# A change to a kernel

A Trainium2 kernel in raw Bass. Each change is traced through the code before it is run; then its result is given, and at the end why.

## The inputs

From the reference program:

~~~python
kernel_name = 'mk_perceiver_d2_seqx_r8_442a14'
~~~

The reference program's inputs, by name, type and shape:

~~~text
x: float32 [64, 32, 512]
ctx_4096: float32 [64, 257, 512]
L0_xattn_Wq: float32 [1536, 512]
L0_xattn_Wk: float32 [384, 512]
L0_xattn_Wv: float32 [384, 512]
L0_xattn_Wo: float32 [512, 1536]
L0_attn_wq: float32 [512, 512]
L0_attn_wk: float32 [512, 128]
L0_attn_wv: float32 [512, 128]
L0_attn_wo: float32 [512, 512]
L0_ffn_weight: float32 [512, 512]
L0_ffn_bias: float32 [512]
L0_ffn_lora_A: float32 [3, 16, 512]
L0_ffn_lora_B: float32 [3, 512, 16]
L0_ffn_lora_start_indices: int32 [4]
L1_xattn_conv_w: float32 [1, 2, 7]
L1_xattn_bn_gamma: float32 [1]
L1_xattn_bn_beta: float32 [1]
L1_attn_w_qkv: float32 [768, 512]
L1_attn_b_qkv: float32 [768]
L1_attn_w_o: float32 [512, 256]
L1_attn_b_o: float32 [512]
L1_ffn_W: float32 [512, 512]
L1_ffn_mask: bool [512, 512]
~~~

## The kernel

This version passes the check below. Parts that the changes do not touch are left out, as marked.

~~~python
from contextlib import ExitStack
import numpy as np
import concourse.bass as bass
from concourse import mybir
F32 = mybir.dt.float32
I32 = mybir.dt.int32
U8 = mybir.dt.uint8
ALU = mybir.AluOpType
ACT = mybir.ActivationFunctionType
AX = mybir.AxisListType
P = 128
B, L, D = 64, 32, 512
CTX = 257
DC = D // P
TB = P // L
NT = B // TB
EPS = 1e-5
KVH, G, HD = 4, 4, 96
KW = KVH * HD
NKT = KW // P
S = CTX + L
TAIL = L + 1
PAIR = 2 * TAIL
TAIL_LOADS = 2 + 2 * TB
XSCALE = 1.0 / float(np.sqrt(np.float32(HD)))
TOPK = 20
GONE = -3.0e38
VH = KW // 2
V_FILLS = ((1, 6), (7, 5), (3, 4), (2,))
# ... lines 30 to 36 stand in the diff
AQ, AKV = AKVH * AG * AD, AKVH * AD
QKH = AKVH * (AG + 1)
ASCALE = 0.25
NLR, BIAS_ROW = 48, 64
EARLY_LOADS, LATE_LOADS = 7, 11
TAPS = 7
EH, EW = 8, 256
def wait(eng, sem, value):
    if not isinstance(value, int) or value > 0:
        eng.wait_ge(sem, value)
def build_program(nc, a):
    ctx = ExitStack()
    with ctx:
        def sb(name, shape, dt=F32):
            return ctx.enter_context(nc.sbuf_tensor(name, shape, dt))
        def sem(name):
            return ctx.enter_context(nc.semaphore(name))
        X = sb("X", [P, NT * D])
        mask = sb("mask", [P, DC, B * L], U8)
        ident = sb("ident", [P, P])
        neghalf = sb("neghalf", [P, 1])
        early = {k: sb(k, shape) for k, shape in (
            ("w_qkv", [P, DC, AQ + 2 * AKV]), ("w_o", [P, AG, D]), ("w_ffn", [P, DC, D]), ("loraA", [P, DC, NLR]),
            ("cos", [P, AD]), ("sin", [P, AD]),
            ("causal", [P, L]),
            ("block16", [P, 4]),
            ("jmask", [P, TB]),
            ("adapter", [NLR, B]),
            ("band", [P, 2, 3 * P]))}
        early_in = sem("early_in")
        square_in = sem("square_in")
        n1 = norm_sems(sem, "n1")
        qkv_filled = sem("l0_qkv_filled")
        ps = ctx.enter_context(nc.psum_tensor("psLane", [P, LANES, 1024], F32))
        def x_tile(t):
            return X[:, bass.ts(t, D)]
        phase_a(nc, a, X, mask, ident, neghalf, x_tile, ps, early, early_in, square_in, n1, qkv_filled)
        phase_rest(nc, a, X, mask, ident, neghalf, x_tile, ps, early, early_in, square_in, n1, qkv_filled)
def phase_a(nc, a, X, mask, ident, neghalf, x_tile, ps, early, early_in, square_in, n1, qkv_filled):
    ctx = ExitStack()
    with ctx:
        def sb(name, shape, dt=F32):
            return ctx.enter_context(nc.sbuf_tensor(name, shape, dt))
        def sem(name):
            return ctx.enter_context(nc.semaphore(name))
        WqT = sb("WqT", [P, DC, NKT * G * P])
        WkT = sb("WkT", [P, DC, KW])
        WvT = sb("WvT", [P, DC, KW])
        WoT = sb("WoT", [P, NKT * G, D])
        clast = sb("clast", [P, DC, B])
        hid = sb("hid", [P, TB, DC, CTX])
        xn = sb("xn", [P, D])
        xnT = sb("xnT", [P, DC, P])
        QT = sb("QT", [HD, KVH, TB, G * L])
        KT = sb("KT", [P, 2, KVH, S])
        V = sb("V", [P, 2, 2, KW])
        spare = [early[k][:].rearrange("p c n -> p (c n)") for k in ("w_ffn", "w_o")]
        vweights = spare[0][:, 0:8 * VH].rearrange("p (i c n) -> p i c n", i=4, c=2)
        vproducts = spare[1][:, 0:7 * VH].rearrange("p (i n) -> p i n", i=7)
        vsums = [spare[i // 2][:, (8 - i // 2) * VH + 2 * P * (i % 2):][:, 0:2 * P].rearrange("p (c n) -> p c n", c=2)
                 for i in range(4)]
        spare_k = early["w_qkv"][:].rearrange("p c n -> p (c n)")
        kweights = spare_k[:, 0:8 * P].rearrange("p (i c n) -> p i c n", i=4, c=2)
        kproducts = spare_k[:, 8 * P:15 * P].rearrange("p (i n) -> p i n", i=7)
        KTtail = spare_k[:, 15 * P:15 * P + KVH * TAILS].rearrange("p (g n) -> p g n", g=KVH)
        xnK = spare_k[:, 15 * P + KVH * TAILS:15 * P + (KVH + DC) * TAILS].rearrange("p (c j n) -> p c j n", c=DC, j=TB)
        Vlat = sb("Vlat", [P, KW])
        Vtail = sb("Vtail", [PAIR, TB, 2, 2 * HD])
        probs = sb("probs", [P, KVH, S])
        probsT = sb("probsT", [P, 2, 2, P])
        probsTail = sb("probsTail", [PAIR, 2, P])
        tails = sb("tails", [P, 2, 2, TAIL])
        unit = sb("unit", [P, 2])
        O = sb("O", [P, KW])
        OT = sb("OT", [P, NKT, G, TB, L])
# ... lines 112 to 146 left out
        wk_in = sem("wk_in")
# ... lines 148 to 155 left out
        kv_evac = sem("kv_evac")
        vweight_step = sem("vweight_step")
        kweight_step = sem("kweight_step")
# ... lines 159 to 161 left out
        vsum_step = sem("vsum_step")
# ... lines 163 to 181 left out
        def kv(t, n):
            if isinstance(t, int) and t == 0 and n < 7:
                return 1 + n
            if isinstance(t, int) and t == -1 and n > 28:
                return 8 + n - 29
            return 6 + 34 * t + n
        def kv_bank(t, n):
            return (kv(t, n) if isinstance(t, int) else n) % 2
# ... lines 190 to 193 left out
        def m_ot(t, j):
            return 6 * t + 1 + j if j < TB - 1 else 6 * (t + 1) - 1 - (1 if isinstance(t, int) and t == NT - 1 else 0)
        def m_proj(t):
            return m_ot(t, TB - 1) + 1
        def m_xt(t):
            return 6 * (t - 1) + 4 if not (isinstance(t, int) and t == 0) else 0
# ... lines 200 to 206 left out
        def _(sp):
# ... lines 208 to 227 left out
            sp.wait_ge(vlast_out, 16)
            def load_tail(t):
                wait(sp, av_done, 16 * t)
                vlast = vlast_dram[bass.ts(t, TB), :].rearrange("(a j) (h n) -> a j h n", a=1, h=2)
                for odd in range(2):
                    at, cols = TAIL * odd, slice(HD * odd, HD * odd + HD)
                    sp.dma_start(Vtail[at:at + 1, :, :, cols], vlast[:, :, :, cols]).then_inc(vtail_in, 16)
                wait(sp, kv_evac, kv(t - 1, 28) + 1)
                for j in range(TB):
                    vlat = Vlat[L * j:L * j + L, :].rearrange("p (h n) -> p h n", h=2)
                    for odd in range(2):
                        at, cols = TAIL * odd + 1, slice(HD * odd, HD * odd + HD)
                        sp.dma_start(Vtail[at:at + L, j, :, cols], vlat[:, :, cols]).then_inc(vtail_in, 16)
            load_tail(0)
            for j in range(2, TB):
                sp.dma_start(hid[:, j, :, 0:CTX], a["ctxT"][j]).then_inc(ctx_in[j], 16)
            sp.dma_start(x_v[:, 1:2], a["x"][:, 1:2]).then_inc(x1_in, 16)
            sp.dma_start(WoT[:], a["WoT"]).then_inc(wo_in, 16)
            sp.dma_start(x_v[:, 2:NT], a["x"][:, 2:NT]).then_inc(x_in, 16)
            def body(t, first, last):
                if last:
                    for k, name in (("loraA", "loraA"),
                                    ("cos", "cos"), ("sin", "sin"), ("causal", "causal"), ("block16", "block16"),
                                    ("jmask", "jmask")):
                        sp.dma_start(early[k][:], a[name]).then_inc(early_in, 16)
                    sp.wait_ge(kt_ready, B)
                    sp.dma_start(early["w_qkv"][:], a["w_qkv0"]).then_inc(early_in, 16)
                    sp.wait_ge(kv_filled, kv(NT - 1, 27) + 1)
                    sp.wait_ge(v_ready, 4 * B)
                    for k, name in (("w_o", "w_o0"), ("w_ffn", "w_ffn0")):
                        sp.dma_start(early[k][:], a[name]).then_inc(square_in, 16)
                    return
                for j in range(TB):
                    sp.wait_ge(kv_filled, kv(t, 7 * j + 6) + 1)
                    sp.wait_ge(topk_step, 8 * (TB * t + j) + 2)
                    sp.dma_start(hid[:, j, :, 0:CTX], a["ctxT"][TB * (t + 1) + j]).then_inc(ctx_in[j], 16)
                load_tail(t + 1)
            over_tiles(sp, body)
        @block.gpsimd
        def _(pool):
            pool.memset(neghalf[:], -0.5).then_inc(zero_done, 1)
            pool.memset(top_last[:], GONE).then_inc(zero_done, 1)
            pool.memset(Vtail[:], 0.0).then_inc(zero_done, 1)
            pool.memset(unit[:], 1.0).then_inc(zero_done, 1)
            pool.wait_ge(zero_done, 4)
            def rstd_of(t):
                wait(pool, xn_ready, t)
                pool.wait_ge(veps_ready, t + 1)
                pool.tensor_tensor(rstd[:], veps[:], neghalf[:], ALU.pow).then_inc(rstd_ready, 1)
            def next_rstd():
                pool.wait_ge(xn_ready, NT)
                norm_rstd(pool, n1, 0, 0, small0, neghalf)
            def gather_tails(t, j, h):
                b = TB * t + j
                pool.wait_ge(exp_done, 4 * b + 2 * h + 2)
                wait(pool, pt_filled, 4 * b + 2 * h - 2)
                own = probs[:, 2 * h:2 * h + 2, 2 * P:S]
                pool.tensor_tensor(tails[:, h], own, unit[:].unsqueeze(2).to_broadcast([P, 2, TAIL]), ALU.mult).then_inc(tails_ready, 1)
            def combine_weights():
                block = lambda k, n: WvT[:, 2 * k:2 * k + 2, VH * n:VH * n + VH]
                for c in range(DC):
                    pool.wait_ge(wv_in[c], 16)
                pool.tensor_tensor(vweights[:, 0], block(0, 1), block(0, 0), ALU.subtract).then_inc(vweight_step, 1)
                pool.tensor_tensor(vweights[:, 2], block(1, 1), block(0, 1), ALU.subtract).then_inc(vweight_step, 1)
                pool.wait_ge(vweight_step, 2)
                pool.tensor_tensor(vweights[:, 1], block(1, 1), vweights[:, 0], ALU.subtract).then_inc(vweight_step, 1)
                pool.wait_ge(vweight_step, 3)
                pool.tensor_tensor(vweights[:, 3], vweights[:, 1], block(1, 0), ALU.subtract).then_inc(vweight_step, 1)
            def combine_k_weights():
                block = lambda k, n: WkT[:, 2 * k:2 * k + 2, P * n:P * n + P]
                pool.wait_ge(wk_in, 16)
                pool.tensor_tensor(kweights[:, 0], block(0, 1), block(0, 0), ALU.subtract).then_inc(kweight_step, 1)
                pool.tensor_tensor(kweights[:, 2], block(1, 1), block(0, 1), ALU.subtract).then_inc(kweight_step, 1)
                pool.wait_ge(kweight_step, 2)
# ... lines 302 to 319 stand in the diff
                pool.wait_ge(kpost_step, 3 * b + 2)
                pool.tensor_tensor(w4, w2, k_product(5), ALU.add).then_inc(kpost_step, 1)
                pool.tensor_tensor(k_block(j, 1, 1), w3, k_product(5), ALU.add).then_inc(k_ready, 1)
            def k_third(t, j):
                b = TB * t + j
                pool.tensor_tensor(k_block(j, 1, 0), w3, k_product(4), ALU.subtract).then_inc(k_ready, 1)
                pool.wait_ge(kpost_step, 3 * b + 3)
                pool.tensor_tensor(k_block(j, 0, 1), w4, k_product(3), ALU.add).then_inc(k_ready, 1)
            def sum_rows(t, j):
                b = TB * t + j
                rows = lambda s, k: hid[:, j, 2 * k:2 * k + 2, P * s:P * s + P]
                pool.wait_ge(ctx_in[j], 16 * (t + 1))
                before = (t, 7 * j - 1) if j else (t - 1, 27)
                if not (isinstance(t, int) and (t, j) == (0, 0)):
                    pool.wait_ge(kv_filled, kv(*before) + 1)
                pool.tensor_tensor(vsums[0], rows(1, 0), rows(1, 1), ALU.add).then_inc(vsum_step, 1)
                pool.tensor_tensor(vsums[2], rows(0, 0), rows(1, 0), ALU.subtract).then_inc(vsum_step, 1)
                pool.wait_ge(vsum_step, 4 * b + 2)
                pool.tensor_tensor(vsums[1], vsums[0], rows(0, 0), ALU.subtract).then_inc(vsum_step, 1)
                pool.wait_ge(vsum_step, 4 * b + 3)
                pool.tensor_tensor(vsums[3], rows(0, 1), vsums[1], ALU.subtract).then_inc(vsum_step, 1)
            at = {n: 2 * f + i for f, fill in enumerate(V_FILLS) for i, n in enumerate(fill)}
            product = lambda n: vproducts[:, at[n], :]
            u2, u3, u4 = product(6), product(7), product(6)
            def v_block(j, s, n):
                return V[:, j % 2, s, VH * n:VH * n + VH]
            def add_first(t, j):
                b = TB * t + j
                pool.wait_ge(kv_evac, kv(t, 7 * j + 3) + 1)
                pool.tensor_tensor(u2, product(1), product(6), ALU.add).then_inc(vpost_step, 1)
                pool.wait_ge(kv_evac, kv(t, 7 * j + 4) + 1)
                pool.wait_ge(vpost_step, 3 * b + 1)
                pool.tensor_tensor(u3, u2, product(7), ALU.add).then_inc(vpost_step, 1)
                pool.wait_ge(vpost_step, 3 * b + 2)
                pool.tensor_tensor(u4, u2, product(5), ALU.add).then_inc(vpost_step, 1)
                wait(pool, av_done, 4 * b - 4)
                pool.tensor_tensor(v_block(j, 1, 1), u3, product(5), ALU.add).then_inc(v_ready, 1)
            def add_second(t, j):
                b = TB * t + j
                pool.wait_ge(kv_evac, kv(t, 7 * j + 5) + 1)
                pool.wait_ge(vpost_step, 3 * b + 3)
                pool.tensor_tensor(v_block(j, 0, 1), u4, product(3), ALU.add).then_inc(v_ready, 1)
                pool.tensor_tensor(v_block(j, 1, 0), u3, product(4), ALU.subtract).then_inc(v_ready, 1)
                pool.wait_ge(kv_evac, kv(t, 7 * j + 6) + 1)
                pool.tensor_tensor(v_block(j, 0, 0), product(1), product(2), ALU.add).then_inc(v_ready, 1)
            def body(t, first, last):
                k_first(t, 0)
                k_second(t, 0)
                k_third(t, 0)
                add_first(t, 0)
                add_second(t, 0)
# ... lines 371 to 386 stand in the diff
                        if not last:
                            sum_rows(t + 1, 0)
                        gather_tails(t, j, 1)
            rstd_of(0)
            combine_weights()
            sum_rows(0, 0)
            combine_k_weights()
            over_tiles(pool, body)
        @block.tensor
        def _(pe):
            def next_bank(t, n):
                wait(pe, kv_evac, kv(t, n) - 1)
                return psKV[:, kv_bank(t, n), :]
            def xt(t):
                pe.wait_ge(xn_ready, t + 1)
                wait(pe, m_evac, m_xt(t))
                for c in range(DC):
                    mm = pe.transpose(psM[:, P * c:P * c + P], xn[:, P * c:P * c + P], ident[:])
                mm.then_inc(m_filled, 1)
            def v_latents(t):
                out = next_bank(t - 1, 28)
                pe.wait_ge(m_evac, m_xt(t) + 1)
                for c in range(DC):
                    mm = pe.matmul(out[:, 0:KW], xnT[:, c, :], WvT[:, c, :], start=(c == 0), stop=(c == DC - 1))
                mm.then_inc(kv_filled, 1)
            def q(t, k):
                out = next_bank(t - 1, kv_q(k))
                for r in range(G):
                    for c in range(DC):
                        w = P * (G * k + r)
                        mm = pe.matmul(out[:, P * r:P * r + P], WqT[:, c, w:w + P], xnT[:, c, :],
                                       start=(c == 0), stop=(c == DC - 1))
                mm.then_inc(kv_filled, 1)
            def k_product(out, j, n):
                columns = lambda s, k: lambda c: hid[:, j, 2 * k + c, P * s:P * s + P]
                summed = lambda i: lambda c: vsums[i][:, c, :]
                block = lambda k, n: lambda c: WkT[:, 2 * k + c, P * n:P * n + P]
                combined = lambda i: lambda c: kweights[:, i, c, :]
                left, right = {1: (block(0, 0), columns(0, 0)), 2: (block(1, 0), columns(0, 1)), 3: (block(1, 1), summed(3)),
                               4: (combined(3), columns(1, 1)), 5: (combined(0), summed(0)), 6: (combined(1), summed(1)),
                               7: (combined(2), summed(2))}[n]
                for c in range(2):
                    mm = pe.matmul(out, left(c), right(c), start=(c == 0), stop=(c == 1))
                return mm
            def k_part(t, j, k):
                out = next_bank(t, 7 * j + k)
# ... lines 433 to 444 stand in the diff
                        pe.wait_ge(vsum_step, sums_made + 4)
                    mm = k_product(out[:, P * i:P * i + P], j, n)
                mm.then_inc(kv_filled, 1)
            def k_tail(t, f):
                out = next_bank(t - 1, kv_tail(f))
                pe.wait_ge(m_evac, m_xt(t) + 1)
                for i, k in enumerate(TAIL_FILLS[f]):
                    for c in range(DC):
                        mm = pe.matmul(out[:, TAILS * i:TAILS * i + TAILS], WkT[:, c, P * k:P * k + P],
                                       xnK[:, c].rearrange("p j n -> p (j n)"), start=(c == 0), stop=(c == DC - 1))
                mm.then_inc(kv_filled, 1)
            def v_product(out, j, n):
                rows = lambda s, k: lambda c: hid[:, j, 2 * k + c, P * s:P * s + P]
                summed = lambda i: lambda c: vsums[i][:, c, :]
                block = lambda k, n: lambda c: WvT[:, 2 * k + c, VH * n:VH * n + VH]
                combined = lambda i: lambda c: vweights[:, i, c, :]
                left, right = {1: (rows(0, 0), block(0, 0)), 2: (rows(0, 1), block(1, 0)), 3: (summed(3), block(1, 1)),
                               4: (rows(1, 1), combined(3)), 5: (summed(0), combined(0)), 6: (summed(1), combined(1)),
                               7: (summed(2), combined(2))}[n]
                for c in range(2):
                    mm = pe.matmul(out, left(c), right(c), start=(c == 0), stop=(c == 1))
                return mm
            def v_part(t, j, f):
                out = next_bank(t, 7 * j + 3 + f)
                for i, n in enumerate(V_FILLS[f]):
                    if n == 6:
                        pe.wait_ge(vsum_step, 4 * (TB * t + j) + 4)
                        if isinstance(t, int) and (t, j) == (0, 0):
                            pe.wait_ge(vweight_step, 4)
                    mm = v_product(out[:, VH * i:VH * i + VH], j, n)
                mm.then_inc(kv_filled, 1)
            def scores(t, j, h):
                b = TB * t + j
                wait(pe, exp_done, 4 * b + 2 * h)
                if h == 0:
                    pe.wait_ge(kt_ready, b + 1)
                for g in (2 * h, 2 * h + 1):
                    mm = pe.matmul(psS[:, g % 2, 0:S], QT[:, g, j, :], KT[0:HD, j % 2, g, :], start=True, stop=True)
                mm.then_inc(s_filled, 1)
            def turn_probs(t, j, g):
                at = 4 * (TB * t + j) + g
                pe.wait_ge(exp_done, at + 1)
                wait(pe, pt_evac, at - 1)
                for k in range(2):
                    mm = pe.transpose(psPT[:, g % 2, P * k:P * k + P], probs[:, g, P * k:P * k + P], ident[:])
                if g % 2:
                    pe.wait_ge(tails_ready, 2 * (TB * t + j) + g // 2 + 1)
                    mm = pe.transpose(psPT[0:PAIR, 1, 2 * P:3 * P], tails[:, g // 2].rearrange("p g n -> p (g n)"), ident[:])
                mm.then_inc(pt_filled, 1)
            def values(t, j, g):
                b = TB * t + j
                pe.wait_ge(pt_evac, 4 * b + g + 1)
                if g == 0:
                    pe.wait_ge(v_ready, 4 * b + 4)
                    pe.wait_ge(vtail_in, 16 * TAIL_LOADS * (t + 1))
                    wait(pe, o_evac, b)
                out = psO[:, HD * g:HD * g + HD]
                cols = slice(HD * g, HD * g + HD)
                pe.matmul(out, probsT[:, g % 2, 0, :], V[:, j % 2, 0, cols], start=(g % 2 == 0), stop=False)
                mm = pe.matmul(out, probsT[:, g % 2, 1, :], V[:, j % 2, 1, cols], start=False, stop=False)
                if g % 2:
                    h = g // 2
                    mm = pe.matmul(psO[:, 2 * HD * h:2 * HD * h + 2 * HD], probsTail[:, h, :], Vtail[:, j, h, :],
                                   start=False, stop=True)
                mm.then_inc(av_done, 1)
            def next_turn():
                pe.wait_ge(m_evac, m_ot(NT - 1, TB - 2) + 1)
                norm_turn(pe, n1, 0, 0, xn0, psM, ident)
            def next_qkv():
                pe.wait_ge(kv_evac, kv(NT - 1, 27) + 1)
                pe.wait_ge(n1["xnT"], 1)
                pe.wait_ge(early_in, 16 * EARLY_LOADS)
                self_qkv(pe, psKV[:, 0], psKV[:, 1], xnT, early["w_qkv"]).then_inc(qkv_filled, 1)
            def turn_out(t, j):
                if isinstance(t, int) and (t, j) == (NT - 1, TB - 1):
# ... lines 520 to 545 left out
            def body(t, first, last):
                k_part(t, 0, 0)
                k_part(t, 0, 1)
                if not first:
                    turn_out(t - 1, TB - 1)
                k_part(t, 0, 2)
                for f in range(4):
                    v_part(t, 0, f)
                if first:
                    pe.wait_ge(wq_in, 64)
                    q(0, 0)
                    q(0, 1)
                    k_tail(0, 0)
                    q(0, 2)
                    k_tail(0, 1)
                    pe.wait_ge(kv_evac, kv(-1, kv_tail(1)) + 1)
                else:
                    project(t - 1)
                for j in range(TB):
                    scores(t, j, 0)
                    if j < TB - 1:
                        k_part(t, j + 1, 0)
                        if j:
                            turn_out(t, j - 1)
                        k_part(t, j + 1, 1)
                    else:
                        v_part(t, j, 2)
                        v_part(t, j, 3)
                        turn_out(t, j - 1)
                    turn_probs(t, j, 0)
                    turn_probs(t, j, 1)
                    if j == TB - 1:
                        next_turn() if last else xt(t + 1)
                    scores(t, j, 1)
                    values(t, j, 0)
                    if j < TB - 1:
                        k_part(t, j + 1, 2)
                        values(t, j, 1)
                        if j < TB - 2:
                            v_part(t, j + 1, 0)
                            v_part(t, j + 1, 1)
                            turn_probs(t, j, 2)
                            turn_probs(t, j, 3)
                            v_part(t, j + 1, 2)
                            v_part(t, j + 1, 3)
                        else:
                            turn_probs(t, j, 2)
                            turn_probs(t, j, 3)
                            v_part(t, j + 1, 0)
                            v_part(t, j + 1, 1)
                    else:
                        if not last:
                            v_latents(t + 1)
                        values(t, j, 1)
                        if not last:
                            q(t + 1, 0)
                        turn_probs(t, j, 2)
                        turn_probs(t, j, 3)
                        if last:
                            next_qkv()
                        else:
                            q(t + 1, 1)
                            k_tail(t + 1, 0)
                            q(t + 1, 2)
                            k_tail(t + 1, 1)
                    values(t, j, 2)
                    values(t, j, 3)
                if first:
                    pe.wait_ge(wo_in, 16)
            over_tiles(pe, body)
            turn_out(NT - 1, TB - 1)
            project(NT - 1)
        @block.scalar
        def _(act):
# ... lines 620 to 634 stand in the diff
                act.wait_ge(kv_filled, kv(t - 1, kv_tail(f)) + 1)
                bank = psKV[:, kv_bank(t - 1, kv_tail(f))]
                for i, k in enumerate(TAIL_FILLS[f]):
                    for g, tile, lo, hi, at in PARTS:
                        if tile == k:
                            ins = act.activation(KTtail[at:at + hi - lo, g], bank[lo:hi, TAILS * i:TAILS * i + TAILS], ACT.Copy)
                ins.then_inc(kv_evac, 1)
            def finish_k(t, j):
                b = TB * t + j
                if j == 0:
                    act.wait_ge(kv_evac, kv(t - 1, kv_tail(1)) + 1)
                act.activation(KT[0:HD, j % 2, :, MAIN:S], KTtail[0:HD, :, TAIL * j:TAIL * j + TAIL], ACT.Copy)
                act.wait_ge(k_ready, 4 * b + 4)
                for k in range(2):
                    ins = act.activation(KT[L * k:L * k + L, j % 2, 3, 0:MAIN], KT[HD:P, j % 2, k, 0:MAIN], ACT.Copy)
                ins.then_inc(kt_ready, 1)
            def evac_v(t, j, f):
                act.wait_ge(kv_filled, kv(t, 7 * j + 3 + f) + 1)
                if f == 0:
                    wait(act, v_ready, 4 * (TB * t + j))
                n = len(V_FILLS[f])
                act.activation(vproducts[:, 2 * f:2 * f + n, :].rearrange("p a n -> p (a n)"),
                               psKV[:, kv_bank(t, 7 * j + 3 + f), 0:VH * n], ACT.Copy).then_inc(kv_evac, 1)
            def evac_v_latents(t):
                wait(act, vtail_in, 16 * TAIL_LOADS * t)
                act.wait_ge(kv_filled, kv(t - 1, 28) + 1)
                act.activation(Vlat[:], psKV[:, kv_bank(t - 1, 28), 0:KW], ACT.Copy).then_inc(kv_evac, 1)
            def evac_q(t, k):
                wait(act, s_filled, 2 * TB * t)
                act.wait_ge(kv_filled, kv(t - 1, kv_q(k)) + 1)
                src = psKV[:, kv_bank(t - 1, kv_q(k)), :].rearrange("p (r j q) -> p r j q", r=G, j=TB)
                for g, tile, lo, hi, at in PARTS:
                    if tile == k:
                        ins = act.activation(QT[at:at + hi - lo, g].rearrange("p j (r q) -> p r j q", r=G), src[lo:hi],
                                             ACT.Copy)
                ins.then_inc(kv_evac, 1)
            def exps(t, j, h):
                b = TB * t + j
                act.wait_ge(nmax_ready, 2 * b + h + 1)
                wait(act, pt_filled, 4 * b + 2 * h - 2)
                if h == 0:
                    wait(act, recip_done, b - 1)
                for g in (2 * h, 2 * h + 1):
                    act.activation(probs[:, g, :], psS[:, g % 2, 0:S], ACT.Exp, bias=nmax[:, g:g + 1],
                                   scale=XSCALE, accum_out=rsum[:, j % 2, g:g + 1]).then_inc(exp_done, 1)
            def evac_probs(t, j, g):
                at = 4 * (TB * t + j) + g
                act.wait_ge(pt_filled, at + 1)
                wait(act, av_done, at - 1)
                ins = act.activation(probsT[:, g % 2].rearrange("p a q -> p (a q)"), psPT[:, g % 2, 0:2 * P], ACT.Copy)
                if g % 2:
                    ins = act.activation(probsTail[:, g // 2, :], psPT[0:PAIR, 1, 2 * P:3 * P], ACT.Copy)
                ins.then_inc(pt_evac, 1)
            act.wait_ge(vlast_filled, 1)
            act.activation(O[0:B, :], psS[0:B, 0, 0:KW], ACT.Copy).then_inc(vlast_evac, 1)
            evac_v_latents(0)
            def body(t, first, last):
                for k in range(NKT):
                    evac_k(t, 0, k)
                for f in range(4):
                    evac_v(t, 0, f)
                if first:
                    evac_q(0, 0)
                    evac_q(0, 1)
                    evac_k_tail(0, 0)
                    evac_q(0, 2)
                    evac_k_tail(0, 1)
                finish_k(t, 0)
                for j in range(TB):
                    exps(t, j, 0)
                    if j < TB - 1:
                        evac_k(t, j + 1, 0)
                        evac_k(t, j + 1, 1)
                    else:
                        evac_v(t, j, 2)
                        evac_v(t, j, 3)
                    evac_probs(t, j, 0)
                    evac_probs(t, j, 1)
                    if last and j == TB - 1:
                        act.wait_ge(n1["xt"], 1)
                        act.activation(xnT[:].rearrange("p c q -> p (c q)"), psM, ACT.Copy).then_inc(n1["xnT"], 1)
# ... lines 716 to 735 stand in the diff
                            evac_q(t + 1, 0)
                        evac_probs(t, j, 2)
                        evac_probs(t, j, 3)
                        if not last:
                            evac_q(t + 1, 1)
                            evac_k_tail(t + 1, 0)
                            evac_q(t + 1, 2)
                            evac_k_tail(t + 1, 1)
            over_tiles(act, body)
        @block.vector
        def _(dve):
            def norm_stats(t):
                wait(dve, xn_ready, t)
                if isinstance(t, int) and t == 1:
                    dve.wait_ge(x1_in, 16)
                dve.bn_stats(stats[:], x_tile(t)).then_inc(stats_done, 1)
                dve.wait_ge(stats_done, 2 * t + 1)
                wait(dve, rstd_ready, t)
                dve.memset(gate[:], 0.0)
                dve.bn_aggr(mv[:], stats[:]).then_inc(stats_done, 1)
                dve.wait_ge(stats_done, 2 * t + 2)
                dve.tensor_scalar(veps[:], mv[:, 1:2], EPS, None, ALU.add).then_inc(veps_ready, 1)
            def norm(t):
                dve.wait_ge(rstd_ready, t + 1)
                wait(dve, m_filled, m_xt(t - 1) + 1 if not (isinstance(t, int) and t == 0) else 0)
                dve.tensor_scalar(xn[:], x_tile(t), mv[:, 0:1], rstd[:, 0:1], ALU.subtract, ALU.mult)\
                   .then_inc(xn_ready, 1)
            def next_stats():
                def before():
                    dve.wait_ge(xn_ready, NT)
                    dve.wait_ge(topk_step, 8 * (TB * (NT - 1) + 1) + 2)
                tile_stats(dve, n1, 0, 0, x_tile(0), small0, gate, before)
            def next_rows():
                dve.wait_ge(m_filled, m_xt(NT - 1) + 1)
                norm_rows(dve, n1, 0, 0, x_tile(0), small0, xn0)
            def evac_xt(t):
                if isinstance(t, int) and t == 0:
                    dve.wait_ge(clast_in, 16)
                else:
                    dve.wait_ge(kv_filled, kv(t - 2, kv_tail(1)) + 1)
                dve.wait_ge(m_filled, m_xt(t) + 1)
                dve.tensor_copy(xnT[:].rearrange("p c q -> p (c q)"), psM)
                dve.tensor_copy(xnK[:, :, :, 0], clast[:, :, bass.ts(t, TB)])
                dve.tensor_copy(xnK[:, :, :, 1:TAIL], psM.rearrange("p (c j q) -> p c j q", c=DC, j=TB))\
                   .then_inc(m_evac, 1)
            def row_max(t, j, h):
                b = TB * t + j
                dve.wait_ge(s_filled, 2 * b + h + 1)
                wait(dve, nmax_ready, 2 * b + h)
                dve.tensor_reduce(rmax[:, 2 * h:2 * h + 2], psS[:, :, 0:S], AX.X, ALU.max).then_inc(rmax_done, 1)
                dve.wait_ge(rmax_done, 2 * b + h + 1)
                wait(dve, exp_done, 4 * b + 2 * h - 2)
                dve.tensor_scalar(nmax[:, 2 * h:2 * h + 2], rmax[:, 2 * h:2 * h + 2], -XSCALE, None, ALU.mult)\
                   .then_inc(nmax_ready, 1)
            def evac_out(t, j):
                b = TB * t + j
                dve.wait_ge(exp_done, 4 * b + 4)
                wait(dve, o_evac, b)
                dve.reciprocal(rinv[:], rsum[:, j % 2, :]).then_inc(recip_done, 1)
                dve.wait_ge(recip_done, b + 1)
                dve.wait_ge(av_done, 4 * b + 4)
                if isinstance(t, int) and (t, j) == (0, 0):
                    dve.wait_ge(vlast_out, 16)
                wait(dve, m_filled, m_ot(t, j) if j else m_ot(t, 0) - 1)
                dve.tensor_tensor(O[:].rearrange("p (g d) -> p g d", g=KVH),
                                  psO[:, 0:KW].rearrange("p (g d) -> p g d", g=KVH),
                                  rinv[:].unsqueeze(2).to_broadcast([P, KVH, HD]), ALU.mult).then_inc(o_evac, 1)
            def evac_ot(t, j):
                dve.wait_ge(m_filled, m_ot(t, j) + 1)
                dve.tensor_copy(OT[:, :, :, j, :], psM[:, 0:KW].rearrange("p (k r q) -> p k r q", k=NKT, r=G))\
                   .then_inc(m_evac, 1)
            def add_projected(t):
                dve.wait_ge(m_filled, m_proj(t) + 1)
                dve.tensor_tensor(x_tile(t), x_tile(t), psM[:], ALU.add).then_inc(m_evac, 1)
# ... lines 810 to 970 left out
def over_lanes(eng, slots, starts, stages):
    run = list(stages.values())
    slot = [slots[name] for name in stages]
    order = sorted((k + x, k, n) for n, x in enumerate(slot) for k in range(1 - LANES, LANES) if 0 <= k + x < LANES)
    opening, closing = starts
    first = sorted((opening[t] + x, t, n) for n, x in enumerate(slot) for t in range(2 * LANES) if t + x < 2 * LANES)
    last = sorted((closing[t + LANES - NT] + x, t, n) for n, x in enumerate(slot) for t in range(NT - LANES, NT)
# ... lines 978 to 985 left out
def layer0(nc, a, X, mask, ident, neghalf, x_tile, ps, bufs, early, square_in, n1, qkv_filled, affine, late, late_in):
    posT, Y, lanes, xn, xnT, small, jmask, ones = bufs
    ctx = ExitStack()
    with ctx:
# ... lines 990 to 993 left out
        w_qkv, w_o, w_ffn, loraA, cos, sin, causal, block16, adapter = (
            early[k] for k in ("w_qkv", "w_o", "w_ffn", "loraA", "cos", "sin", "causal", "block16", "adapter"))
# ... lines 996 to 1011 left out
        def after_first(stage):
            return lambda t, u: None if isinstance(t, int) and t == 0 else stage(t, u)
# ... lines 1014 to 1041 left out
        def _(pool):
# ... lines 1043 to 1059 left out
            def first_rstd(t, u):
                norm_rstd(pool, n1, t, u, small, neghalf)
                if isinstance(t, int) and t == 1:
# ... lines 1063 to 1083 left out
        def _(pe):
# ... lines 1085 to 1097 left out
            def scores(t, u):
                pe.wait_ge(s["qt_ready"], t + 1)
                pe.wait_ge(s["kd_ready"], t + 1)
                for j in range(TB):
                    for a in range(2):
                        lo, at = 64 * a, 512 * a + P * j
                        mm = pe.matmul(ps[:, u, at:at + P], QT[lo:lo + 64, u, j], Kd(u)[lo:lo + 64, j],
# ... lines 1105 to 1111 left out
            def values(t, u):
                pe.wait_ge(s["pt_ready"], t + 1)
                w = TB * (AD + 1)
                for g in range(AKVH):
                    at = 512 * (g // 4) + w * (g % 4)
                    mm = pe.matmul(ps[:, u, at:at + w], pT(u)[:, P * g:P * g + P], Vd[:, u, g], start=True, stop=True)
# ... lines 1118 to 1123 left out
            def project(t, u):
                pe.wait_ge(s["ot_ready"], t + 1)
                if isinstance(t, int) and t == 0:
# ... lines 1127 to 1138 left out
            def lora_up(t, u):
                if isinstance(t, int) and t == 0:
# ... lines 1141 to 1150 left out
        def _(act):
# ... lines 1152 to 1156 left out
            def spread_v(t, u):
                if isinstance(t, int) and t < 2:
# ... lines 1159 to 1191 left out
        def _(dve):
# ... lines 1193 to 1240 left out
            def lora_mask(t, u):
                dve.wait_ge(s["lora_filled"], t + 1)
                if isinstance(t, int) and t == 0:
# ... lines 1244 to 1277 left out
def mix_gates(nc, neghalf, ps, Y, ones, blend, band, affine, late, late_in):
    ctx = ExitStack()
    with ctx:
# ... lines 1281 to 1299 left out
        def _(pe):
            pe.wait_ge(mean_step, 2)
            for o in range(DC):
                pairs = [(i, ch) for i in (o - 1, o, o + 1) if 0 <= i < DC for ch in range(2)]
                for n, (i, ch) in enumerate(pairs):
                    at = P * (o - i + 1)
                    mm = pe.matmul(conv[:, 2 * B * o:2 * B * (o + 1)], band[:, ch, at:at + P],
# ... lines 1307 to 1358 left out
def layer1(nc, a, X, mask, ident, neghalf, x_tile, ps, bufs, blend, late):
    posT, Y, lanes, xn, xnT, small, jmask, ones = bufs
    ctx = ExitStack()
    with ctx:
# ... lines 1363 to 1366 left out
        w_qkv, w_o, w_ffn, b_qk, b_v, b_o, keep = (
            late[k] for k in ("w_qkv", "w_o", "w_ffn", "b_qk", "b_v", "b_o", "keep"))
# ... lines 1369 to 1388 left out
        def _(sp):
            def store(t, u):
                sp.wait_ge(s["ffn_added"], t + 1)
                if isinstance(t, int):
# ... lines 1393 to 1419 left out
        def _(pe):
# ... lines 1421 to 1443 left out
            def values(t, u):
                pe.wait_ge(s["pt_ready"], t + 1)
                pe.wait_ge(s["v_ready"], t + 1)
                for h in range(EH):
                    n, at = h // 4, L * (h % 4)
                    mm = pe.matmul(high(u)[at:at + L, P * n:P * n + P], V[:, u, L * h:L * h + L],
                                   pT(u)[:, P * h:P * h + P], start=True, stop=True, tile_position=(0, at))
# ... lines 1451 to 1635 left out
~~~

## The check

Each version is built for the chip and then run in the instruction-level simulator with its race detector on. The run must end, and the outputs must be finite and agree with the reference within bounds. A version can fail by a data race, a semaphore race, a deadlock, NaN or inf, wrong values, a read of memory that it has not written, or a refusal by the build. The simulator fills memory that was never written with NaN and refuses most reads of bytes that still belong to an earlier tile.

## Change 1, to the kernel above

~~~diff
--- before.py
+++ after.py
@@ -30,7 +30,7 @@
 K_ROWS = [(0, 0, 96), (3, 0, 32), (1, 0, 96), (3, 32, 64), (2, 0, 96), (3, 64, 96)]
 PARTS = [(0, 0, 0, 96, 0), (3, 0, 96, 128, 0), (1, 1, 0, 96, 0), (3, 1, 96, 128, 32), (2, 2, 0, 96, 0), (3, 2, 96, 128, 64)]
 MAIN, TAILS = 2 * P, TB * TAIL
-K_FILLS = ((), (1, 2, 4, 5), (6, 7, 3))
+K_FILLS = ((1, 2, 5, 4), (6, 7, 3), ())
 TAIL_FILLS = ((0, 1), (2,))
 LANES = 4
 AKVH, AG, AD = 8, 4, 16
@@ -302,18 +302,18 @@
                 pool.tensor_tensor(kweights[:, 1], block(1, 1), kweights[:, 0], ALU.subtract).then_inc(kweight_step, 1)
                 pool.wait_ge(kweight_step, 3)
                 pool.tensor_tensor(kweights[:, 3], kweights[:, 1], block(1, 0), ALU.subtract).then_inc(kweight_step, 1)
-            k_at = {n: 4 * (f - 1) + i for f, fill in enumerate(K_FILLS) for i, n in enumerate(fill)}
+            k_at = {n: 4 * f + i for f, fill in enumerate(K_FILLS) for i, n in enumerate(fill)}
             k_product = lambda n: kproducts[:, k_at[n], :]
             w2, w3, w4 = k_product(6), k_product(7), k_product(6)
             def k_block(j, s, n):
                 return KT[:, j % 2, n, P * s:P * s + P]
             def k_first(t, j):
-                pool.wait_ge(kv_evac, kv(t, 7 * j + 1) + 1)
+                pool.wait_ge(kv_evac, kv(t, 7 * j) + 1)
                 wait(pool, s_filled, 2 * (TB * t + j) - 2)
                 pool.tensor_tensor(k_block(j, 0, 0), k_product(1), k_product(2), ALU.add).then_inc(k_ready, 1)
             def k_second(t, j):
                 b = TB * t + j
-                pool.wait_ge(kv_evac, kv(t, 7 * j + 2) + 1)
+                pool.wait_ge(kv_evac, kv(t, 7 * j + 1) + 1)
                 pool.tensor_tensor(w2, k_product(1), k_product(6), ALU.add).then_inc(kpost_step, 1)
                 pool.wait_ge(kpost_step, 3 * b + 1)
                 pool.tensor_tensor(w3, w2, k_product(7), ALU.add).then_inc(kpost_step, 1)
@@ -371,16 +371,16 @@
                 for j in range(TB):
                     if j < TB - 1:
                         sum_rows(t, j + 1)
+                        if j:
+                            add_second(t, j)
                         gather_tails(t, j, 0)
                         k_first(t, j + 1)
+                        k_second(t, j + 1)
+                        k_third(t, j + 1)
                         if j == 1:
                             next_rstd() if last else rstd_of(t + 1)
-                        k_second(t, j + 1)
                         gather_tails(t, j, 1)
-                        k_third(t, j + 1)
                         add_first(t, j + 1)
-                        if j < TB - 2:
-                            add_second(t, j + 1)
                     else:
                         gather_tails(t, j, 0)
                         add_second(t, j)
@@ -433,12 +433,13 @@
                 sums_made = 4 * (TB * t + j)
                 if k == 0:
                     pe.wait_ge(ctx_in[j], 16 * (t + 1))
+                if k == 2:
                     for c in range(DC):
                         mm = pe.matmul(out[:, 0:MAIN], WkT[:, c, 2 * P:3 * P], hid[:, j, c, 0:MAIN],
                                        start=(c == 0), stop=(c == DC - 1))
                 for i, n in enumerate(K_FILLS[k]):
-                    if n == 4 and isinstance(t, int) and (t, j) == (0, 0):
-                        pe.wait_ge(kweight_step, 4)
+                    if n in (5, 4) and isinstance(t, int) and (t, j) == (0, 0):
+                        pe.wait_ge(kweight_step, 1 if n == 5 else 4)
                     if n == 5:
                         pe.wait_ge(vsum_step, sums_made + 1)
                     if n == 6:
@@ -620,15 +621,15 @@
             def evac_k(t, j, k):
                 act.wait_ge(kv_filled, kv(t, 7 * j + k) + 1)
                 bank = psKV[:, kv_bank(t, 7 * j + k)]
-                if k == 0:
+                if k == 2:
                     wait(act, s_filled, 2 * (TB * t + j) - 2)
                     for g, tile, lo, hi, at in PARTS:
                         if tile == 2:
                             ins = act.activation(KT[at:at + hi - lo, j % 2, g, 0:MAIN], bank[lo:hi, 0:MAIN], ACT.Copy)
                 else:
-                    if k == 1:
+                    if k == 0:
                         wait(act, k_ready, 4 * (TB * t + j))
-                    at, n = 4 * (k - 1), len(K_FILLS[k])
+                    at, n = 4 * k, len(K_FILLS[k])
                     ins = act.activation(kproducts[:, at:at + n].rearrange("p a n -> p (a n)"), bank[:, 0:P * n], ACT.Copy)
                 ins.then_inc(kv_evac, 1)
             def evac_k_tail(t, f):
@@ -716,20 +717,20 @@
                     exps(t, j, 1)
                     if j < TB - 2:
                         evac_k(t, j + 1, 2)
+                        finish_k(t, j + 1)
                         evac_v(t, j + 1, 0)
                         evac_v(t, j + 1, 1)
                         evac_probs(t, j, 2)
                         evac_probs(t, j, 3)
-                        finish_k(t, j + 1)
                         evac_v(t, j + 1, 2)
                         evac_v(t, j + 1, 3)
                     elif j == TB - 2:
                         evac_k(t, j + 1, 2)
+                        finish_k(t, j + 1)
                         evac_probs(t, j, 2)
                         evac_probs(t, j, 3)
                         evac_v(t, j + 1, 0)
                         evac_v(t, j + 1, 1)
-                        finish_k(t, j + 1)
                     else:
                         if not last:
                             evac_v_latents(t + 1)
~~~

### Trace

1. The hunks, in order.
- `K_FILLS` goes from `((), (1,2,4,5), (6,7,3))` to `((1,2,5,4), (6,7,3), ())`, so K products sit in parts 0 and 1.
- Pool: `k_at` uses `4 * f + i`; `k_first` waits on part 0's `kv_evac`, `k_second` on part 1's.
- Pool body: `add_second(t, j)` moves into trip j for j = 1, 2; `k_second` and `k_third` follow `k_first`; `rstd_of` comes after them.
- PE `k_part`: the direct 256-column product moves to k == 2; a first-trip `kweight_step` wait is added for n == 5.
- ACT `evac_k`: direct copy at k == 2, `kproducts` slots at `4 * k`, `k_ready` wait at k == 0.
- ACT body: `finish_k` moves ahead of the `evac_v` and `evac_probs` calls.

2. Slots. `k_at` is 1→0, 2→1, 5→2, 4→3, 6→4, 7→5, 3→6. `evac_k` for k=0 copies 4·128 = 512 columns into slots 0..3, for k=1 384 columns into 4..6. PE places product i of a part at `out[:, P * i:...]`, the same order. Seven slots match `kproducts`, and 512 fp32 is one bank. Product 5 reaches slot 2 and `k_product(5)` reads slot 2. Part 2 has an empty fill, but its direct product defines `mm` and writes 256 columns. Part 0 keeps `ctx_in` ahead of all reads of `hid[:, j]`, and PE is in order, so part 2 is covered.

3. Are both parts evacuated before Pool reads? `k_first` reads 1 and 2 after `kv(t, 7*j) + 1`. `k_second` reads 1, 6, 7, 5 after `kv(t, 7*j + 1) + 1`. `k_third` reads 4 and 3, covered by that same wait. Number check at t=0, j=0: kv(0,0)=1, kv(0,1)=2, so the waits are 2 and 3; the Vlat evacuation is number 0, increment 1. This agrees.

4. Can `kproducts` be overwritten early? ACT k=0 waits `k_ready >= 4 * b`, that is, all four block writes of b-1. The last reads slots 4 and 6 (`w4`, product 3), and the write before it reads `w3` and product 4. k=1 follows on ACT behind that wait. In Pool, `w2` goes into slot 4 after kpost of the previous item, `w3` after `3*b+1`, `w4` after `3*b+2`, and the read of `w4` after `3*b+3`. Closed.

5. KT reuse. `k_first` waits `s_filled >= 2*b - 2`, the second scores of b-2, which used the same `j % 2` half. Part 2's ACT copy has the same wait, and `finish_k` now always comes later on ACT than part 2, so its tail and row writes are behind it too. The previous `finish_k` read of `KT[HD:P, ...]` at b-2 is before scores(b-2) through `kt_ready`. Pool writes g = 0, 1 only; part 2 writes g = 2 and rows 64..95 of g = 3, so they are disjoint.

6. First-trip weights. PE part 0 takes 1, 2, then n=5: `kweight_step >= 1` and `vsum_step >= 1`. It reads `kweights[:, 0]` and `vsums[0]`. Can `kweight_step >= 1` be met by the second subtract (`kweights[:, 2]`)? Both are Pool instructions with no wait between them. The Trainium skill's GPSIMD page warns that Q7 cores run ahead of each other, but an instruction's completion requires all eight cores. It calls each core's queue strict FIFO (TensorE page), so each core finishes its share of the first before the second; the second cannot complete before the first. Then n=4 waits for 4, which covers 6 and 7's `kweights[:, 1]` and `[:, 2]` in part 1. `vsum_step >= sums_made + 4` precedes n=6, which comes before 7 and 3. Closed.

7. Does PE now wait for sums too early? Part 0 at (t, j+1) needs the first increment of `sum_rows(t, j+1)`. That needs `kv_filled` of v_part(t, j, 3): for j+1=1, issued before `scores(t,0,0)`; for j+1=2 and 3, in trips 0 and 1. For (t+1, 0), `sum_rows(t+1, 0)` needs v_part(t,3,3), issued in trip 3 before turn_probs. At (0,0) it is bound only to the load and `combine_weights`. No cycle. `sum_rows` overwrites `vsums` only after that last v part, which follows all K parts on PE.

8. `add_second`: before, items 1 and 2 came at the end of trips 0 and 1; now at the start of trips 1 and 2, with item 0 in the prologue and item 3 in the else branch. Each runs once. It waits for evac_v(t, j, 2) and (t, j, 3); for j=1, 2 ACT does these in trip j-1. For j=3 they come in ACT trip 3 after exps(3,0), while Pool needs only exp_done before it. PE values(t,j,0) wait for `v_ready >= 4*b+4`, which Pool reaches without needing values of b. Is `vproducts` overwritten? evac_v(t, j+1, 0) waits `v_ready >= 4*(b+1)`, meaning add_second(t, j). V's reuse wait stays in `add_first`, earlier on Pool.

9. `finish_k` early on ACT, trip j=1: ACT does exps(1,0), evac_k(2,0), evac_k(2,1), probs 0 and 1, exps(1,1), evac_k(2,2), then waits `k_ready >= 4*b+4` for item 2. Pool trip 1: sum_rows, add_second(t,1), gather 0 (`exp_done 4*b+2`, `pt_filled 4*b-2`), k_first, k_second, k_third. All need only ACT work before `finish_k`. `rstd_of` now follows k_third, so it cannot hold `finish_k`. PE v_part(2, 1) needs part 2's evacuation, which ACT does before `finish_k`. turn_probs(…,3) needs gather 1, which Pool reaches before add_first. The j=2 trip is alike. In trip 3 nothing of `finish_k` runs.

10. Is `rstd_of(t+1)` now late enough to hang DVE? It comes after k_second(t,2), which needs part 1 of item 2, issued by PE after `turn_out(t, 0)`; that depends on DVE output work for item 0 if it waits on `o_evac`. If DVE waited for `rstd_ready` before that evac_out, a cycle would form. The DVE body's order is left out. `next_stats` waits for `topk_step` of item 1, which suggests statistics after item 1's top-k starts, but does not settle where `norm` stands. This stays an open, unproven risk.

11. Last tile. SP overwrites `w_qkv` after `kt_ready >= B`; that follows finish_k(NT-1, 3), so all `kproducts` reads are done, and so are `KTtail` reads and PE's `kweights` reads (evacuated parts). `w_o` and `w_ffn` still wait for kv_filled of part 27 and `v_ready 4*B`, which now comes from the unchanged else branch. `kv_evac` keeps its ACT order 0, 1, 2, 3.., because `finish_k` does not increment it; the bank parity holds.

12. Weighing. No printed line gives a race, a stale read or a wrong slot. The riskiest new access is PE's read of `kweights[:, 0]` for n=5, closed by `pe.wait_ge(kweight_step, 1 if n == 5 else 4)`. The `k_ready` wait moved to k == 0 closes the reuse of `kproducts`. The only remaining doubt is a deadlock through `rstd_of`, with the deciding DVE order unprinted. The forecast is a pass.

Verdict before the run: it passes the check (chance of passing: 88 in 100).

### Result

The version passed the check. It also gave the right result on a Trainium2 chip.

## Why change 1 passed

A near version failed with a data race:

~~~text
RaceCondition: Single-core race (core 0)
WRITE(w_qkv) without proper synchronization with prior op READ(w_qkv) which is PE instruction #19, but this WRITE is only synchronized with PE instructions through #0.
Prior Instruction I-970 :  PE Matmult wait:S[vsum_step]>=1 out=[dt.float32@psLane_set+768:[[4096, 128], [1, 128]]] in=[dt.float32@w_ffn_set+1536:[[2048, 128], [1, 128]], dt.float32@w_qkv_set:[[3072, 128], [1, 128]]] start_tensor_calc=True stop_tensor_calc=False tile_size=(128, 128) tile_position=(0, 0) 
[cut]
~~~

From that version to this one:

~~~diff
--- before.py
+++ after.py
@@ -439,6 +439,6 @@
                                        start=(c == 0), stop=(c == DC - 1))
                 for i, n in enumerate(K_FILLS[k]):
-                    if n == 4 and isinstance(t, int) and (t, j) == (0, 0):
-                        pe.wait_ge(kweight_step, 4)
+                    if n in (5, 4) and isinstance(t, int) and (t, j) == (0, 0):
+                        pe.wait_ge(kweight_step, 1 if n == 5 else 4)
                     if n == 5:
                         pe.wait_ge(vsum_step, sums_made + 1)
~~~

The easiest place to break was the first K part of the first batch. With `K_FILLS = ((1, 2, 5, 4), (6, 7, 3), ())`, product 5 now comes before product 4. Product 5 reads `combined(0)`, which is `kweights[:, 0]` inside `w_qkv`, and `combine_k_weights` writes it on Pool with a `kweight_step` increment.

In the near version only `n == 4` waited on `kweight_step`. PE's matmul for product 5 waited only for `vsum_step` to reach 1. Pool issues `sum_rows(0, 0)` before `combine_k_weights()`, so `vsum_step >= 1` says nothing about the `kweights` writes. The message fits: the matmul carries `wait:S[vsum_step]>=1`, its output starts at `psLane_set+768` (512 for bank 1, plus 256 for product slot 2), it reads `w_qkv_set` at offset 0, and the write is not ordered with it.

This version adds `pe.wait_ge(kweight_step, 1 if n == 5 else 4)` under `if n in (5, 4)`. The first increment follows the write of `kweights[:, 0]`. The value 4 at `n == 4` covers slot 3, and slots 1 and 2 for products 6 and 7. The deciding rule comes from the code and the message: a read on another engine needs a wait that covers its producer's write, as the one on `kweight_step` does here.

The trace in hindsight. Step 6 decided it: it names the read of `kweights[:, 0]` for n=5 and the wait that closes it. Step 6 also supports value 1 with per-core FIFO order and completion over all eight cores; the simulator run agrees.

Two steps say "only" too strongly, without harm. Step 7 binds the first sums at (0, 0) only to the load and `combine_weights`, but `rstd_of(0)` also stands before `sum_rows(0, 0)` on Pool and waits for `veps_ready`. Step 8 says that Pool needs only `exp_done` before `add_second(t, 3)`, but `gather_tails` also waits for `pt_filled`, which PE raises in trip 2.

Step 10 leaves a deadlock open through `rstd_of` because the vector engine's body order is left out, but the diff shows that the dependence it names is not new. Before the change, `k_first(t, 2)` already waited for `kv(t, 7 * j + 1) + 1`, the evacuation of part 1, ahead of `rstd_of(t + 1)`; now `k_second(t, 2)` makes that same wait there. The passing run agrees: no hang in the simulator, and the chip gave the right result. Steps 2 to 5 recount correctly: slots 0 to 3 and 4 to 6, `kv(0,0)=1`, `kv(0,1)=2`.

To carry over. When products are reordered within a fill, check that each one's first-use waits, here on `kweight_step` for combined weights, still stand before the earliest product that reads a combined operand; a wait on another semaphore of the same producer does not cover what that producer issues after its increment.
